# Reordering of the segment-0 attention loop on ScalarE, VectorE and TensorE, with the routing-rank matmuls moved to another PSUM bank

A Trainium2 kernel in raw Bass, reviewed for correctness before it was run.

## The reference

~~~python
import numpy as np
import jax
import jax.numpy as jnp
def _softmax(x, axis=-1):
    return jax.nn.softmax(x, axis=axis)
def _gelu(x):
    return jax.nn.gelu(x, approximate=True)
def _silu(x):
    return jax.nn.silu(x)
def _sigmoid(x):
    return jax.nn.sigmoid(x)
def _layernorm(x, axis=-1, eps=1e-05):
    m = jnp.mean(x, axis=axis, keepdims=True)
    v = jnp.var(x, axis=axis, keepdims=True)
    return (x - m) / jnp.sqrt(v + eps)
def _scatter_add(tgt, idx, src, axis=0):
    return tgt.at[idx].add(src)
def _segment_sum(src, seg, n):
    return jax.ops.segment_sum(src, seg, n)
kernel_name = 'mk_hybrid_d1_jaxref_r8_e7793c'
def setup_inputs(seed: int=0):
    np.random.seed(seed)
    _w = jnp.asarray
    def _L0_attn_a_setup():
        import jax, jax.numpy as jnp
        import numpy as np
        D_MODEL = 128
        D_QK = 128
        NUM_HEADS = 16
        HEAD_DIM = D_QK // NUM_HEADS
        V_DIM = D_MODEL // NUM_HEADS
        B, S = (2, 256)
        key = jax.random.key(seed)
        ks = jax.random.split(key, 9)
        sc = 0.02
        return {'x': jax.random.normal(ks[0], (B, S, D_MODEL), dtype=jnp.float32), 'Wqk': jax.random.normal(ks[1], (D_MODEL, 2 * D_QK), dtype=jnp.float32) * sc, 'bqk': jax.random.normal(ks[2], (2 * D_QK,), dtype=jnp.float32) * sc, 'Wv': jax.random.normal(ks[3], (D_MODEL, D_MODEL), dtype=jnp.float32) * sc, 'bv': jax.random.normal(ks[4], (D_MODEL,), dtype=jnp.float32) * sc, 'Wn': jax.random.normal(ks[5], (D_MODEL, NUM_HEADS), dtype=jnp.float32) * sc, 'bn': jax.random.normal(ks[6], (NUM_HEADS,), dtype=jnp.float32) * sc, 'Wo': jax.random.normal(ks[7], (D_MODEL, D_MODEL), dtype=jnp.float32) * sc, 'bo': jax.random.normal(ks[8], (D_MODEL,), dtype=jnp.float32) * sc}
    _L0_attn_a_in = _L0_attn_a_setup()
    def _L0_attn_b_setup():
        import jax, jax.numpy as jnp
        import numpy as np
        D_MODEL = 128
        N_HEADS = 16
        key = jax.random.key(seed)
        ks = jax.random.split(key, 9)
        B, L, D = (4, 256, D_MODEL)
        s = 1.0 / np.sqrt(D)
        return {'x': jax.random.normal(ks[0], (B, L, D), dtype=jnp.float32), 'wq': jax.random.normal(ks[1], (D, D), dtype=jnp.float32) * s, 'bq': jnp.zeros((D,), dtype=jnp.float32), 'wk': jax.random.normal(ks[2], (D, D), dtype=jnp.float32) * s, 'bk': jnp.zeros((D,), dtype=jnp.float32), 'wv': jax.random.normal(ks[3], (D, D), dtype=jnp.float32) * s, 'bv': jnp.zeros((D,), dtype=jnp.float32), 'wo': jax.random.normal(ks[4], (D, D), dtype=jnp.float32) * s, 'bo': jnp.zeros((D,), dtype=jnp.float32)}
    _L0_attn_b_in = _L0_attn_b_setup()
    def _L0_ffn_setup():
        import math
        import jax, jax.numpy as jnp
        from jax import lax
        import numpy as np
        E = 16
        K = 2
        CF = 1.25
        key = jax.random.key(seed)
        k0, k1, k2, k3, k4 = jax.random.split(key, 5)
        B, S, D, H = (2, 256, 128, 128)
        scale = 0.02
        return {'x': jax.random.normal(k0, (B, S, D), dtype=jnp.float32), 'router_w': jax.random.normal(k1, (D, E), dtype=jnp.float32) * scale, 'gate_w': jax.random.normal(k2, (E, D, H), dtype=jnp.float32) * scale, 'up_w': jax.random.normal(k3, (E, D, H), dtype=jnp.float32) * scale, 'down_w': jax.random.normal(k4, (E, H, D), dtype=jnp.float32) * scale}
    _L0_ffn_in = _L0_ffn_setup()
    _d = {'L0_attn_a_x': _L0_attn_a_in['x'], 'L0_attn_a_Wqk': _L0_attn_a_in['Wqk'], 'L0_attn_a_bqk': _L0_attn_a_in['bqk'], 'L0_attn_a_Wv': _L0_attn_a_in['Wv'], 'L0_attn_a_bv': _L0_attn_a_in['bv'], 'L0_attn_a_Wn': _L0_attn_a_in['Wn'], 'L0_attn_a_bn': _L0_attn_a_in['bn'], 'L0_attn_a_Wo': _L0_attn_a_in['Wo'], 'L0_attn_a_bo': _L0_attn_a_in['bo'], 'L0_attn_b_wq': _L0_attn_b_in['wq'], 'L0_attn_b_bq': _L0_attn_b_in['bq'], 'L0_attn_b_wk': _L0_attn_b_in['wk'], 'L0_attn_b_bk': _L0_attn_b_in['bk'], 'L0_attn_b_wv': _L0_attn_b_in['wv'], 'L0_attn_b_bv': _L0_attn_b_in['bv'], 'L0_attn_b_wo': _L0_attn_b_in['wo'], 'L0_attn_b_bo': _L0_attn_b_in['bo'], 'L0_ffn_router_w': _L0_ffn_in['router_w'], 'L0_ffn_gate_w': _L0_ffn_in['gate_w'], 'L0_ffn_up_w': _L0_ffn_in['up_w'], 'L0_ffn_down_w': _L0_ffn_in['down_w']}
    _x0 = _d['L0_attn_a_x']
    _d['L0_attn_a_x'] = jax.random.normal(jax.random.fold_in(jax.random.key(seed), 1), (16, 512, 128), dtype=_x0.dtype)
    del _x0
    return _d
def reference(L0_attn_a_x, L0_attn_a_Wqk, L0_attn_a_bqk, L0_attn_a_Wv, L0_attn_a_bv, L0_attn_a_Wn, L0_attn_a_bn, L0_attn_a_Wo, L0_attn_a_bo, L0_attn_b_wq, L0_attn_b_bq, L0_attn_b_wk, L0_attn_b_bk, L0_attn_b_wv, L0_attn_b_bv, L0_attn_b_wo, L0_attn_b_bo, L0_ffn_router_w, L0_ffn_gate_w, L0_ffn_up_w, L0_ffn_down_w):
    def _L0_attn_a_ref(x, Wqk, bqk, Wv, bv, Wn, bn, Wo, bo):
        import jax, jax.numpy as jnp
        import numpy as np
        D_MODEL = 128
        D_QK = 128
        NUM_HEADS = 16
        HEAD_DIM = D_QK // NUM_HEADS
        V_DIM = D_MODEL // NUM_HEADS
        B, S = (2, 256)
        b, s, _ = x.shape
        qk = x @ Wqk + bqk
        v = x @ Wv + bv
        n = x @ Wn + bn
        qk = qk.reshape(b, s, 2, NUM_HEADS, HEAD_DIM)
        q, k = (qk[:, :, 0], qk[:, :, 1])
        v = v.reshape(b, s, NUM_HEADS, V_DIM)
        scores = jnp.einsum('bthd,bshd->bhts', q, k)
        mask = jnp.tril(jnp.ones((s, s), dtype=scores.dtype))
        n_exp = jnp.exp(jnp.transpose(n, (0, 2, 1)))
        attn = scores * mask / n_exp[:, :, :, None]
        ctx = jnp.einsum('bhts,bshd->bthd', attn, v)
        ctx = ctx.reshape(b, s, D_MODEL)
        return ctx @ Wo + bo
    def _L0_attn_b_ref(x, wq, bq, wk, bk, wv, bv, wo, bo):
        import jax, jax.numpy as jnp
        import numpy as np
        D_MODEL = 128
        N_HEADS = 16
        B, L, D = x.shape
        H = N_HEADS
        d_k = D // H
        scale = 1.0 / np.sqrt(d_k).astype(np.float32)
        def proj(w, b):
            return (x @ w.T + b).reshape(B, L, H, d_k).transpose(0, 2, 1, 3)
        Q = proj(wq, bq)
        K = proj(wk, bk)
        V = proj(wv, bv)
        scores = jnp.einsum('bhqd,bhkd->bhqk', Q, K) * scale
        u = min(L, max(1, int(np.log(L))))
        top_u = jax.lax.top_k(scores.max(axis=-1), u)[1]
        q_sel = jnp.take_along_axis(Q, top_u[..., None], axis=2)
        attn = jax.nn.softmax(jnp.einsum('bhud,bhkd->bhuk', q_sel, K) * scale, axis=-1)
        ctx = jnp.einsum('bhuk,bhkd->bhud', attn, V)
        bi = jnp.arange(B)[:, None, None]
        hi = jnp.arange(H)[None, :, None]
        padded = jnp.zeros((B, H, L, d_k), dtype=x.dtype).at[bi, hi, top_u].set(ctx)
        out = padded.transpose(0, 2, 1, 3).reshape(B, L, D)
        return out @ wo.T + bo
    def _L0_ffn_ref(x, router_w, gate_w, up_w, down_w):
        import math
        import jax, jax.numpy as jnp
        from jax import lax
        import numpy as np
        E = 16
        K = 2
        CF = 1.25
        B, S, D = x.shape
        xf = x.reshape(-1, D)
        T = B * S
        capacity = max(1, math.ceil(T * K / E * CF))
        Cbuf = K * capacity
        logits = xf @ router_w
        probs = jax.nn.softmax(logits, axis=-1)
        w, idx = lax.top_k(probs, K)
        oh = jax.nn.one_hot(idx, E, dtype=w.dtype)
        rank = jnp.cumsum(oh, axis=0) - oh
        myrank = jnp.sum(rank * oh, axis=-1)
        keep = myrank < capacity
        w = jnp.where(keep, w, 0.0)
        flat_e = idx.reshape(-1)
        flat_w = w.reshape(-1)
        keep_f = keep.reshape(-1)
        tok = jnp.repeat(jnp.arange(T, dtype=jnp.int32), K)
        ohk = jax.nn.one_hot(flat_e, E, dtype=jnp.int32) * keep_f[:, None].astype(jnp.int32)
        pos = jnp.cumsum(ohk, axis=0) - ohk
        slot = jnp.sum(pos * ohk, axis=-1)
        e_idx = jnp.where(keep_f, flat_e, E)
        dispatch = jnp.full((E + 1, Cbuf), T, dtype=jnp.int32).at[e_idx, slot].set(tok)
        wbuf = jnp.zeros((E + 1, Cbuf), dtype=w.dtype).at[e_idx, slot].set(flat_w)
        dispatch = dispatch[:E]
        wbuf = wbuf[:E]
        x_pad = jnp.concatenate([xf, jnp.zeros((1, D), xf.dtype)], axis=0)
        xe = x_pad[dispatch]
        gate = jnp.einsum('ecd,edh->ech', xe, gate_w)
        up = jnp.einsum('ecd,edh->ech', xe, up_w)
        hidden = jax.nn.silu(gate) * up
        out = jnp.einsum('ech,ehd->ecd', hidden, down_w)
        out = out * wbuf[:, :, None]
        combined = jnp.zeros((T + 1, D), dtype=xf.dtype).at[dispatch.reshape(-1)].add(out.reshape(-1, D))
        return combined[:T].reshape(B, S, D)
    x = L0_attn_a_x
    x = x + _L0_attn_a_ref(_layernorm(x, axis=-1), L0_attn_a_Wqk, L0_attn_a_bqk, L0_attn_a_Wv, L0_attn_a_bv, L0_attn_a_Wn, L0_attn_a_bn, L0_attn_a_Wo, L0_attn_a_bo)
    x = x + _L0_ffn_ref(_layernorm(x, axis=-1), L0_ffn_router_w, L0_ffn_gate_w, L0_ffn_up_w, L0_ffn_down_w)
    x = x + _L0_attn_b_ref(_layernorm(x, axis=-1), L0_attn_b_wq, L0_attn_b_bq, L0_attn_b_wk, L0_attn_b_bk, L0_attn_b_wv, L0_attn_b_bv, L0_attn_b_wo, L0_attn_b_bo)
    x = x + _L0_ffn_ref(_layernorm(x, axis=-1), L0_ffn_router_w, L0_ffn_gate_w, L0_ffn_up_w, L0_ffn_down_w)
    return x
_drawn_inputs = setup_inputs
def setup_inputs(seed=0):
    import zlib
    import numpy as np
    out = dict(_drawn_inputs(seed))
    spreads = {'L0_attn_b_bq': (0.0, 0.609),
     'L0_attn_b_bk': (0.0, 0.601),
     'L0_attn_b_bv': (0.0, 0.743),
     'L0_attn_b_bo': (0.0, 0.1)}
    factors = {'L0_attn_a_bn': 8.0,
     'L0_attn_a_bo': 2.681,
     'L0_ffn_router_w': 8.0,
     'L0_ffn_gate_w': 8.0,
     'L0_ffn_up_w': 8.0,
     'L0_ffn_down_w': 8.0}
    for name, (base, spread) in spreads.items():
        noise = np.random.default_rng([zlib.crc32(name.encode()), seed]).standard_normal(out[name].shape)
        drawn = base * np.exp(spread * noise) if base else spread * noise
        out[name] = jnp.asarray(drawn.astype(out[name].dtype))
    for name, factor in factors.items():
        out[name] = (out[name] * factor).astype(out[name].dtype)
    return out
~~~

## The kernel before

This version passed the check below.

Parts that the change does not touch are left out, as marked.

~~~python
from contextlib import ExitStack
import concourse.bass as bass
from concourse import mybir
F32 = mybir.dt.float32
BF16 = mybir.dt.bfloat16
I32 = mybir.dt.int32
U32 = mybir.dt.uint32
ALU = mybir.AluOpType
ACT = mybir.ActivationFunctionType
AX = mybir.AxisListType
P = 128
D = 128
H = 16
DH = D // H
GH = 4
NG = H // GH
E = 16
K = 2
B = 16
SEQ = 512
TB = SEQ // P
T = B * SEQ
NT = T // P
CAP = -(-T * K * 5 // (E * 4))
UT = 2
UR = UT * P
SPAN = K * CAP + UR
GU = 2
GT = GU * UT
NX = 4
FIRST = (0, 0, B // 2)
LAST = (B, B // 2, B)
UNITS = tuple(-(-((b1 - b0) * SEQ * K // UR + E - 1) // (GU * NX)) * GU * NX for b0, b1 in zip(FIRST, LAST))
GRP = tuple(n // GU for n in UNITS)
GBASE = (0, GRP[0], GRP[0] + GRP[1])
TABLE = max(UNITS)
DUMMY = E * SPAN
UNSENT = DUMMY + UR
ZROW = tuple(n * UR for n in UNITS)
SEND2 = 3 * B // 2
MID = B // 2
TOPU = 6
QG = P // NG
UA = TB * NG
RING = 3
PAIRS = TB * H // 2
HALF = SEQ // 2
LOWEST = -3.0e38
SLOTU = 8
EPS = 1e-5
SCALE = float(DH) ** -0.5
CALLS = B + 3
LNMAX = -(-K * CAP // UR)
def build(nc, w, out):
    ctx = ExitStack()
    with ctx:
        def sb(name, shape, dt=F32):
            return ctx.enter_context(nc.sbuf_tensor(name, shape, dt))
        def pb(name):
            return ctx.enter_context(nc.psum_tensor(name, [P, 512], F32))
        def sem(name):
            return ctx.enter_context(nc.semaphore(name))
        dispA = nc.dram_tensor("dispA", [DUMMY + UR, D], F32).ap()
        dispB = nc.dram_tensor("dispB", [DUMMY + UR, D], F32).ap()
        disp = (dispA, dispA, dispB)
        ybuf0 = nc.dram_tensor("ybuf0", [ZROW[0] + P, D], F32).ap()
        ybufA = nc.dram_tensor("ybufA", [ZROW[1] + P, D], F32).ap()
        ybufB = nc.dram_tensor("ybufB", [ZROW[2] + P, D], F32).ap()
# ... lines 69 to 195 left out
        VSTEP = D + DH
# ... lines 197 to 212 left out
        pair = [ctx.enter_context(nc.psum_tensor(f"pair{i}", [P, 2, 512], F32)) for i in range(RING)]
# ... lines 214 to 231 left out
        WLOADS = 20
        def settle(eng):
            eng.sem_inc(s["settled"], 1)
        AHEAD = 16
# ... lines 236 to 265 left out
        BLANK = 16 * (5 + E)
        ZEROED = (16 * (5 + E), 16 * (5 + 3 * E), 16 * (5 + 3 * E))
# ... lines 268 to 272 left out
        def _(sp):
# ... lines 274 to 316 left out
            def experts(seg):
# ... lines 318 to 325 left out
                for h in range(2):
                    sp.wait_ge(s[f"sent{h}"], 16 * TB * K * (LAST[seg] + (B if seg else 0)) // 2)
                if seg == 1:
                    sp.wait_ge(s["bsc_done"], 2 * PAIRS * (B - 1))
# ... lines 330 to 361 left out
        def _(pool):
# ... lines 363 to 404 left out
            def send(g, i, h):
                pool.wait_ge(s["slots_ready"], g + 1)
                area = dispB if g >= SEND2 else dispA
                if g == SEND2:
                    pool.wait_ge(s["zeroed"], 16 * (5 + 2 * E))
                for j in range(TB):
                    for k in range(K):
                        pool.indirect_dma_start(
                            out=area, out_offset=bass.IndirectOffsetOnAxis(ap=sli[h][:, K * j + k:K * j + k + 1], axis=0),
                            in_=xnf[h][:, j, :], in_offset=None, bounds_check=DUMMY - 1, oob_is_err=False,
                        ).then_inc(s[f"sent{h}"], 16)
            def sent(i, h):
                pool.wait_ge(s[f"sent{h}"], (i + 1) * 16 * TB * K)
                pool.sem_inc(s["xnf_free"], 1)
            def fetch(g, h):
                pool.wait_ge(s["slg_ready"], g + 1)
                settle(pool)
                for j in range(TB * K):
                    pool.indirect_dma_start(
                        out=yg[h][:, j, :], out_offset=None, in_=ybuf[0 if g < B else 1 if g < SEND2 else 2],
                        in_offset=bass.IndirectOffsetOnAxis(ap=slg[h][:, j:j + 1], axis=0),
                    ).then_inc(s[f"got{h}"], 16)
# ... lines 427 to 445 left out
            def masked_v(b, h, c, first=False):
                pool.wait_ge(s["tok_ready"], 2 * b + 2)
                if not first:
                    pool.wait_ge(s["pv_done"], (b - 1) * UA + GH * (c + 1))
                dst = vm[:, c, :].rearrange("p (j x) -> p j x", x=VSTEP)[:, :, 0:D].rearrange(
                    "p j (g y) -> p j g y", y=GH * DH)[:, :, :, 0:DH]
                src = toks[h][:, c, D:2 * D].rearrange("p (g j d) -> p j g d", g=NG, j=GH)
                pool.tensor_copy(dst, src).then_inc(s["vm_ready"], 1)
            def attention_a(b, u, h, last=True, next=True, fetch=True, before=True):
# ... lines 455 to 492 left out
            def body(b, u, h, x, last=True, next=True, fetch_=True, before=True):
                if not next:
                    for g in range(NX):
                        copies(1, g)
# ... lines 497 to 508 left out
                if last:
                    normed(b - 1, b - 1 + B, xnf[1 - h], "ffn", 0, b + 2 + CALLS)
                if fetch_:
                    normed(b + 2, b + 2 + B, xnb[(x + 2) % 4], "att", int(last), b + 2 + CALLS)
# ... lines 513 to 516 left out
            for g in range(GRP[1]):
# ... lines 518 to 523 left out
                if g == 10:
                    normed(B - 1, 2 * B - 1, xnf[1], "ffn", 0, B + 2 + CALLS)
                if g == 15:
                    send(2 * B - 1, B - 1, 1)
# ... lines 528 to 537 left out
        def _(act):
# ... lines 539 to 542 left out
            act.wait_ge(s["wnr"], 2)
            def turned(n, kind, dst, src=bank[0]):
                act.wait_ge(s[kind + "_tp_done"], n + 1)
                act.activation(dst[:, :], src[:, :], ACT.Copy).then_inc(s[kind + "_xT_ready"], 1)
            def apply_norm(b, n, dst, kind, q, call):
                act.wait_ge(s["rstd_ready"], call + 1)
                if kind == "ffn":
                    act.wait_ge(s["xnf_free"], n + 1)
                for j in range(TB):
                    at = q * TB + j
                    last = act.activation(dst[:, j, :], xs[:, b * TB + j, :], ACT.Identity, bias=nmr[:, at:at + 1],
                                          scale=rstd[:, at:at + 1])
                last.then_inc(s[kind + "_xn_ready"], 1)
            def route_exp(g):
                act.wait_ge(s["lsub_done"], g + 1)
                act.activation(lexp[:, :, :], lsub[:, :, :], ACT.Exp).then_inc(s["lexp_done"], 1)
            act.wait_ge(s["consts3"], 1)
            def log_scale(b):
                act.wait_ge(s["n_done"], b + 1)
                act.activation(einv[:, :], bank[3][:, :], ACT.Exp, bias=cols[:, 2:3], scale=-1.0).then_inc(s["einv_ready"], 1)
            def keys_turns(b, h):
                act.wait_ge(s["k_done"], b + 1)
                act.activation(kTs[h][:, 0:SEQ], bank[3][:, :], ACT.Identity, bias=cols[:, 1:2]).then_inc(s["kT_ready"], 1)
                act.wait_ge(s["qT_ready"], b + 1)
                for j in range(GH):
                    last = act.activation(apart[h][:, j, :], qTs[h][:, :], ACT.Copy, scale=inturn[:, j:j + 1])
                last.then_inc(s["turns_ready"], 1)
            def context_a(b):
                act.wait_ge(s["pv_done"], b * UA + UA)
                act.activation(ctxT[:, :], bank[1][:, :], ACT.Copy).then_inc(s["ctxT_ready"], 1)
            def attention_a(b, u, h, last=True, next=True, fetch=True, before=True):
                if before:
                    route_exp(b - 2)
                if last:
                    context_a(b - 1)
                if next:
                    turned(b + 1, "att", xnT, bank[3])
                    log_scale(b + 1)
                if last:
                    apply_norm(b - 1, b - 1, xnf[1 - h], "ffn", 0, b + 2)
                if next:
                    keys_turns(b + 1, 1 - h)
                if fetch:
                    apply_norm(b + 2, b + 2, xna, "att", int(last), b + 2)
                if last:
                    turned(b - 1, "ffn", xfT)
            apply_norm(0, 0, xna, "att", 0, 0)
            turned(0, "att", xnT, bank[3])
            log_scale(0)
            keys_turns(0, 0)
            apply_norm(1, 1, xna, "att", 0, 1)
            each_batch_b(act, attention_a)
            route_exp(B - 2)
            context_a(B - 1)
            apply_norm(B - 1, B - 1, xnf[1], "ffn", 0, B + 2)
            turned(B - 1, "ffn", xfT)
            route_exp(B - 1)
            def experts(seg, pieces=None):
                base, G = GBASE[seg], GRP[seg]
                def xT(g):
                    act.wait_ge(s["xe_tp"], g + 1 + base)
                    act.activation(xeT[g % 2][:, :, :].rearrange("p j d -> p (j d)"), (bank[2] if seg else bank[0])[:, :],
                                   ACT.Copy).then_inc(s["xeT_ready"], 1)
                def silu(g):
                    act.wait_ge(s["gu_done"], g + 1 + base)
                    act.activation(sg[g % 2][:, :, :].rearrange("p j n -> p (j n)"), bank[3 + 2 * (g % 2)][:, :],
                                   ACT.Silu).then_inc(s["silu_done"], 1)
                def copies(g, ex):
                    act.wait_ge(s["y_done"], base + g - NX + 1)
                    for u in range(GU):
                        last = act.activation(unit_w[g % NX][:, u, :], f_w[:, bass.ds(ex[u], 1), :].rearrange("p a n -> p (a n)"),
                                              ACT.Copy)
                    last.then_inc(s["unit_w_act"], 1)
                if seg == 0:
                    clear_tails(act, seg, range(E // 2, E))
                xT(0)
                ex = ()
                for g in range(G):
                    if g + 1 < G:
                        xT(g + 1)
                    silu(g)
                    if seg == 2 and 2 <= g < G - 2:
# ... lines 625 to 662 left out
            def body(b, u, h, x, last=True, next=True, fetch=True, before=True):
                for n in range(PAIRS):
# ... lines 665 to 667 left out
                    if before and n == 5:
                        turned(b - 2 + B, "ffn", xfT)
                    if next and n == 7:
                        turned(b + 1 + B, "att", xnT)
                    if before and n == 9:
                        route_exp(b - 2 + B)
# ... lines 674 to 687 left out
            act.activation(voutb[:, :], bank[1][:, 0:D], ACT.Copy).then_inc(s["voutb_done"], 1)
            turned(B, "att", xnT)
            masked_q(0, 0)
            keys(0, 0)
            each_four(act, body)
            def pieces(g):
                if g == 0:
                    largest(B - 1)
                if g == 1:
                    turned(2 * B - 2, "ffn", xfT)
                if g == 2:
                    selected_x(B - 1)
# ... lines 700 to 706 left out
                if g == 12:
                    turned(2 * B - 1, "ffn", xfT)
                if g == 13:
                    route_exp(2 * B - 1)
# ... lines 711 to 713 left out
        def _(dve):
            dve.sem_inc(s["y_ready"], 1)
            dve.sem_inc(s["rk_done"], 1)
            dve.wait_ge(s["consts2"], 1)
            dve.tensor_reduce(headof[:, :], headpos[:, :, :], AX.X, ALU.add).then_inc(s["headof_done"], 1)
# ... lines 719 to 746 left out
            def newton(call, W, steps):
                for r in steps:
                    y, z = lny[r % 2], (lny[1 - r % 2] if r < 2 else rstd)
                    dve.wait_ge(s["rs"], call * 11 + 2 + 3 * r)
                    dve.tensor_tensor(lnt[:, 0:W], y[:, 0:W], y[:, 0:W], ALU.mult).then_inc(s["rs"], 1)
# ... lines 752 to 760 left out
            def norm(call, *batches, parts=range(5)):
                W = len(batches) * TB
# ... lines 763 to 773 left out
            def route_max(g, at):
# ... lines 775 to 778 left out
                dve.tensor_tensor(lsub[:, :, :], lg, lmax[:, :].unsqueeze(2).to_broadcast([P, TB, E]),
                                  ALU.subtract).then_inc(s["lsub_done"], 1)
            def route_best(g):
                dve.wait_ge(s["lexp_done"], g + 1)
                for j in range(TB):
                    last = dve.max(top8[:, j, :], lexp[:, j, :])
                last.then_inc(s["top_done"], 1)
                dve.tensor_reduce(lsum[:, :], lexp[:, :, :], AX.X, ALU.add).then_inc(s["lsum_done"], 1)
            def route_which(g):
                dve.wait_ge(s["top_done"], g + 1)
                for j in range(TB):
                    last = dve.max_index(top8i[:, j, :], top8[:, j, :], lexp[:, j, :])
                last.then_inc(s["topi_done"], 1)
            def route_choice(g):
                dve.wait_ge(s["lsum_done"], g + 1)
                dve.reciprocal(linv[:, :], lsum[:, :]).then_inc(s["linv_done"], 1)
# ... lines 795 to 802 left out
                last.then_inc(s["oneh_done"], 1)
            def route_counts(g):
                dve.wait_ge(s["oneh_done"], g + 1)
                dve.tensor_reduce(ohnew[:, :], oneh[:, :, :, :].rearrange("p t k e -> p (k e) t"), AX.X,
                                  ALU.add).then_inc(s["ohnew_done"], 1)
                dve.tensor_scalar(sbase[:, :, :], topf[:, :, :], float(SPAN), None, ALU.mult).then_inc(s["sbase_done"], 1)
                if g >= SEND2:
# ... lines 810 to 812 left out
                    dve.tensor_reduce(left[:, :, :].rearrange("p t k -> p (t k)"), leftoh[:, :, :], AX.X,
                                      ALU.add).then_inc(s["lefts"], 1)
            def route_top(g):
                route_best(g)
                route_which(g)
                route_choice(g)
                route_counts(g)
            def route_ranks(g, at):
                dve.wait_ge(s["rank_done"], g + 1)
                dve.tensor_tensor(rkoh[:, :, :], at[:, P:2 * P].rearrange("p (t e) -> p t e", e=E),
# ... lines 823 to 825 left out
                dve.wait_ge(s["rkoh_done"], g + 1)
                dve.tensor_reduce(rank[:, :, :].rearrange("p t k -> p (t k)"), rkoh[:, :, :], AX.X, ALU.add).then_inc(s["rk_done"], 1)
            def route_kept(b, g):
                dve.wait_ge(s["rk_done"], g + 2)
                if g >= SEND2:
                    dve.wait_ge(s["lefts"], 2 * (g - SEND2) + 2)
                    dve.tensor_tensor(keep[:, :, :], rank[:, :, :], left[:, :, :], ALU.is_lt)
                else:
                    dve.tensor_scalar(keep[:, :, :], rank[:, :, :], float(CAP), None, ALU.is_lt)
                dve.tensor_tensor(soff[:, :, :], rank[:, :, :], ksign[:, :, :], ALU.mult).then_inc(s["soff_done"], 1)
# ... lines 836 to 852 left out
            def route_rows(b, g, h, at):
                route_ranks(g, at)
                route_kept(b, g)
                route_slots(b, g, h)
            dve.wait_ge(s["w_in"], 16 * 13)
            def scaled_q(b, h):
                dve.wait_ge(s["einv_ready"], b + 1)
                dve.wait_ge(s["q_done"], b + 1)
                dve.scalar_tensor_tensor(out=qTs[h][:, :], in0=bank[0][:, :], scalar=cols[:, 0:1], in1=einv[:, :],
                                         op0=ALU.add, op1=ALU.mult).then_inc(s["qT_ready"], 1)
            def k_and_v(b, h, half):
                dve.wait_ge(s["kv_done"], 2 * b + half + 1)
                dve.tensor_tensor(toks[h][:, 2 * half:2 * half + 2, :], bank[3][:, :].rearrange("p (t n) -> p t n", t=2),
                                  a_kvb[:, :].unsqueeze(1).to_broadcast([P, 2, 2 * D]), ALU.add).then_inc(s["tok_ready"], 1)
            def masked_scores(b, n, first):
                if not (first and n < 2 * NG):
                    dve.wait_ge(s["pv_done"], b * UA + n - 2 * NG + 1)
                dve.wait_ge(s["sc_done"], b * UA + n + 1)
                dve.tensor_tensor(pT[n % (2 * NG)][:, :, :], bank[4 + n % 4].rearrange("p (j t) -> p j t", j=GH),
                                  causal[:, :].unsqueeze(1).to_broadcast([P, GH, P]), ALU.mult).then_inc(s["pT_ready"], 1)
            def masked_state(b, c):
                dve.wait_ge(s["state_done"], b * (TB - 1) + c + 1)
                dve.tensor_tensor(stm[c][:, :].rearrange("p (h d) -> p h d", h=H),
                                  bank[2][:, 0:D].rearrange("p (h d) -> p h d", h=H),
                                  headof[:, :].unsqueeze(2).to_broadcast([P, H, DH]), ALU.mult).then_inc(s["stm_ready"], 1)
            def residual_a(b):
                dve.wait_ge(s["bias_added"], b + 1)
                dve.wait_ge(s["o_done"], b + 1)
                xb = xs[:, tiles_of(b), :]
                dve.tensor_tensor(xb, xb, bank[0][:, :].rearrange("p (t d) -> p t d", t=TB), ALU.add).then_inc(s["x1_ready"], 1)
                dve.wait_ge(s["x1_ready"], b + 1)
            def attention_a(b, u, h, last=True, next=True, fetch=True, before=True):
                call = b + 2
                W = TB * (int(last) + int(fetch))
                if fetch:
                    dve.wait_ge(s[f"x_in{h}"], 16 * (u + 2))
                    fresh = batch_stats(int(last), b + 2)
                    if not last:
                        fresh.then_inc(s["stats"], 1)
                for g in range(NG):
                    masked_scores(b, g, not last)
                if before:
                    route_top(b - 2)
                masked_state(b, 0)
                if last:
                    residual_a(b - 1)
                    batch_stats(0, b - 1).then_inc(s["stats"], 1)
                for g in range(NG):
                    masked_scores(b, NG + g, not last)
                row_moments(call, W)
                newton(call, W, range(3))
                row_shift(call, W)
                if before:
                    route_ranks(b - 2, bank[0])
                for g in range(NG):
                    masked_scores(b, 2 * NG + g, not last)
                if next:
                    scaled_q(b + 1, 1 - h)
                masked_state(b, 1)
                if before:
                    route_kept(b - 2, b - 2)
                    route_slots(b - 2, b - 2, h)
                for g in range(NG):
                    masked_scores(b, 3 * NG + g, not last)
                if next:
                    k_and_v(b + 1, 1 - h, 0)
                masked_state(b, 2)
                if next:
                    k_and_v(b + 1, 1 - h, 1)
                if last:
                    route_max(b - 1, bank[0])
            dve.wait_ge(s["x_in0"], 16)
            norm(0, 0)
            scaled_q(0, 0)
            for half in range(2):
                k_and_v(0, 0, half)
            dve.wait_ge(s["x_in1"], 16)
            norm(1, 1)
            each_batch_b(dve, attention_a)
            b = B - 2
            route_top(b)
            route_rows(b, b, 0, bank[0])
            b = B - 1
            residual_a(b)
            norm(B + 2, b)
            route_max(b, bank[0])
            route_top(b)
            route_rows(b, b, 1, bank[0])
            links = [0]
            def link(ins):
                links[0] += 1
                ins.then_inc(s["tb"], 1)
                dve.wait_ge(s["tb"], links[0])
            def table_counts(seg, at):
                new = at[:, 0:K * E].rearrange("p (k e) -> p k e", k=K)
                dve.wait_ge(s["counts_done"], seg + 1)
                if seg == 2:
                    link(dve.tensor_tensor(cnt[:, :, :], new, capleft[:, :, :], ALU.min))
                else:
                    link(dve.tensor_scalar(cnt[:, :, :], new, float(CAP), None, ALU.min))
                dve.memset(ohsum[:, :], 0.0)
                dve.tensor_tensor(tailf[:, :], ebase[:, :], cnt[:, 1, :], ALU.add)
                link(dve.tensor_tensor(ntok[:, :], cnt[:, 0, :], cnt[:, 1, :], ALU.add))
                if seg == 1:
                    dve.tensor_scalar(capleft[:, :, :], cnt[:, :, :], -1.0, float(CAP), ALU.mult, ALU.add)
# ... lines 958 to 984 left out
            def table_slots(seg, part=range(3)):
                cols = slice(FIRST[seg] * TB * K, LAST[seg] * TB * K)
                n = (LAST[seg] - FIRST[seg]) * TB * K
                if 0 in part:
                    dve.wait_ge(s["w_ready"], LAST[seg] + (B if seg else 0))
                    link(dve.tensor_tensor(whose[:, 0:n, :], expt[:, cols].unsqueeze(2).to_broadcast([P, n, E]),
                                           eiota[:, :].unsqueeze(1).to_broadcast([P, n, E]), ALU.is_equal))
# ... lines 992 to 1093 left out
            def residual(b):
                dve.wait_ge(s["bias_added"], b + B + 1)
                dve.wait_ge(s["bo_done"], b + 1)
                xb = xs[:, tiles_of(b), :]
                dve.tensor_tensor(xb, xb, bank[1][:, :].rearrange("p (t d) -> p t d", t=TB), ALU.add).then_inc(s["x1_ready"], 1)
                dve.wait_ge(s["x1_ready"], b + B + 1)
            def body(b, u, h, x, last=True, next=True, fetch=True, before=True):
                for n in range(PAIRS):
# ... lines 1102 to 1118 left out
                    if before and n == 11:
                        route_top(b - 2 + B)
                    if last and n == 13:
                        selected_q(b - 1)
# ... lines 1123 to 1138 left out
                    if 28 <= n < 32:
                        norm(b + 2 + CALLS, *([b - 1] if last else []), *([b + 2] if fetch else []),
                             parts=((0,), (1,), (2,), (3,))[n - 28])
                    if n == 31:
                        if next:
                            dve.wait_ge(s["att_xn_ready"], b + B + 2)
                        if before:
                            dve.wait_ge(s["ffn_xn_ready"], b + B - 1)
                        norm(b + 2 + CALLS, *([b - 1] if last else []), *([b + 2] if fetch else []), parts=(4,))
            indices(1, 1)
            add_first(0, 0, 0)
# ... lines 1150 to 1160 left out
            def pieces(g):
# ... lines 1162 to 1168 left out
                if g == 3:
                    selected_q(b)
                    route_top(b - 1 + B)
                if g == 4:
                    selected_max(b)
# ... lines 1174 to 1188 left out
                if g == 14:
                    route_top(b + B)
                if g == 15:
                    route_rows(b, b + B, 1, bank[1])
# ... lines 1193 to 1212 left out
            EARLY = (GRP[2] - 4) // 3
# ... lines 1214 to 1223 left out
        def _(pe):
            def turn(n, kind, src, dst=bank[0]):
                pe.wait_ge(s[kind + "_xn_ready"], n + 1)
                for j in range(TB):
                    last = pe.transpose(dst[:, j * P:(j + 1) * P], src[:, j, :], ident[:, :])
                last.then_inc(s[kind + "_tp_done"], 1)
            def logits(g, lg):
                pe.wait_ge(s["ffn_xT_ready"], g + 1)
                for j in range(TB):
                    last = pe.matmul(lg[:, j * E:(j + 1) * E], xfT[:, j * P:(j + 1) * P], rt_w[:, :], start=True, stop=True)
                last.then_inc(s["logits_done"], 1)
            def ranks(g, lg):
                pe.wait_ge(s["oneh_done"], g + 1)
                KE = K * E
# ... lines 1238 to 1257 left out
            def project_kv(b, half):
                if half:
                    pe.wait_ge(s["tok_ready"], 2 * b + 1)
                else:
                    pe.wait_ge(s["kT_ready"], b + 1)
                for j in range(2):
# ... lines 1264 to 1267 left out
            def scores_a(b, h, c, first):
                if not (first and c == 0):
                    pe.wait_ge(s["pT_ready"], b * UA + NG * c)
                for g in range(NG):
                    at = slice(QG * g, QG * (g + 1))
                    pe.matmul(bank[4 + g][:, :].rearrange("p (j t) -> p j t", j=GH), kTs[h][at, c * P:(c + 1) * P],
                              apart[h][at, :, c * P:(c + 1) * P], start=True, stop=True).then_inc(s["sc_done"], 1)
            def state(b, h, c):
                if c:
                    pe.wait_ge(s["stm_ready"], b * (TB - 1) + c)
                else:
                    pe.wait_ge(s["tok_ready"], 2 * b + 2)
                pe.matmul(bank[2][:, 0:D], toks[h][:, c, 0:D], toks[h][:, c, D:2 * D], start=(c == 0), stop=True,
                          skip_group_check=True).then_inc(s["state_done"], 1)
            def values(b, h, c):
                if c:
                    pe.wait_ge(s["stm_ready"], b * (TB - 1) + c)
                    pe.matmul(bank[1][:, c * P:(c + 1) * P], stm[c - 1][:, :], qTs[h][:, c * P:(c + 1) * P],
                              start=True, stop=False, skip_group_check=True)
                pe.wait_ge(s["pT_ready"], b * UA + NG * (c + 1))
                pe.wait_ge(s["vm_ready"], b * TB + c + 1)
                for j in range(GH):
                    for g in range(NG):
                        at = QG * g
                        last = pe.matmul(bank[1][at:at + QG, c * P:(c + 1) * P], vm[:, c, j * P + at:j * P + at + QG],
                                         pT[c % 2 * NG + g][:, j, :], start=(c == 0 and j == 0), stop=(j == GH - 1),
                                         skip_group_check=True)
                        if j == GH - 1:
                            last.then_inc(s["pv_done"], 1)
            def out_a(b):
                pe.wait_ge(s["ctxT_ready"], b + 1)
                for j in range(TB):
                    last = pe.matmul(bank[0][:, j * D:(j + 1) * D], ctxT[:, j * P:(j + 1) * P], a_wo[:, :], start=True, stop=True)
                last.then_inc(s["o_done"], 1)
            def attention_a(b, u, h, last=True, next=True, fetch=True, before=True):
                pe.wait_ge(s["kT_ready"], b + 1)
                pe.wait_ge(s["turns_ready"], b + 1)
                scores_a(b, h, 0, not last)
                if last:
                    values(b - 1, 1 - h, TB - 1)
                state(b, h, 0)
                if next:
                    turn(b + 1, "att", xna, bank[3])
                if last:
                    if before:
                        pe.wait_ge(s["lsub_done"], b - 1)
                    out_a(b - 1)
                scores_a(b, h, 1, not last)
                if last:
                    pe.wait_ge(s["ctxT_ready"], b)
                values(b, h, 0)
                if next:
                    project_n(b + 1)
                if before:
                    pe.wait_ge(s["x1_ready"], b)
                    ranks(b - 2, bank[0])
                scores_a(b, h, 2, not last)
                state(b, h, 1)
                if next:
                    if before:
                        pe.wait_ge(s["rk_done"], b)
                    elif last:
                        pe.wait_ge(s["x1_ready"], b)
                    project_q(b + 1)
                values(b, h, 1)
                if next:
                    project_k(b + 1)
                scores_a(b, h, 3, not last)
                state(b, h, 2)
                if next:
                    project_kv(b + 1, 0)
                if last:
                    if next:
                        pe.wait_ge(s["qT_ready"], b + 2)
                    turn(b - 1, "ffn", xnf[1 - h])
                values(b, h, 2)
                if next:
                    project_kv(b + 1, 1)
                if last:
                    logits(b - 1, bank[0])
            turn(0, "att", xna, bank[3])
            project_n(0)
            project_q(0)
            project_k(0)
            for half in range(2):
                project_kv(0, half)
            each_batch_b(pe, attention_a)
            values(B - 1, 1, TB - 1)
            ranks(B - 2, bank[0])
            pe.wait_ge(s["rk_done"], B)
            out_a(B - 1)
            turn(B - 1, "ffn", xnf[1])
            logits(B - 1, bank[0])
            ranks(B - 1, bank[0])
            def counts(seg, at):
                pe.wait_ge(s["ohsum_done"], LAST[seg] + (B if seg else 0))
                pe.matmul(at[:, 0:K * E], onesb[:, :], ohsum[:, :], start=True, stop=True).then_inc(s["counts_done"], 1)
            def table_rows(seg, at):
                pe.wait_ge(s["tb"], 17 * seg + 11)
                for n, src in enumerate((trow, texpc)):
                    last = pe.matmul(at[0:1, n * TABLE:(n + 1) * TABLE], src[:, 0:1], ident[:, 0:TABLE], start=True, stop=True)
                last.then_inc(s["table_done"], 1)
            def experts(seg, pieces=None):
                base, G = GBASE[seg], GRP[seg]
                if seg == 0:
                    pe.wait_ge(s["w_in2"], 16 * 11)
                def turn_x(g):
                    r = g % NX
                    pe.wait_ge(s[f"xe_in{r}"], ((base + g) // NX + 1) * 16 * GU)
                    pe.wait_ge(s["xeT_ready"], g + base)
                    for j in range(GT):
                        last = pe.transpose((bank[2] if seg else bank[0])[:, j * P:(j + 1) * P], xe[r][:, j, :], ident[:, :])
                    last.then_inc(s["xe_tp"], 1)
                def gate_up(g):
                    h, r = g % 2, g % NX
                    pe.wait_ge(s["xeT_ready"], g + 1 + base)
                    pe.wait_ge(s["unit_w_ready"], min(g, NX - 1 if seg == 2 else g) + 1 + base)
                    if seg == 2 and g >= NX:
                        pe.wait_ge(s["unit_w_act"], g - NX + 1)
# ... lines 1387 to 1419 left out
            def scores(b, h, n, first):
                t, j, a = n // (H // 2), n % (H // 2) // 2, n % 2
                for q in range(2):
                    if n >= RING:
                        pe.wait_ge(s["bmax_done"], 2 * (b * PAIRS + n - RING) + q + 1)
                    elif not first:
                        pe.wait_ge(s["bmax_done"], 2 * (b * PAIRS - (PAIRS - 1 - n) % RING) + q - 1)
                    at = slice(QG * (2 * a + q), QG * (2 * a + q + 1))
# ... lines 1428 to 1472 left out
            def body(b, u, h, x, last=True, next=True, fetch=True, before=True):
                pe.wait_ge(s["bkT_ready"], b + 1)
                pe.wait_ge(s["kdiff_done"], b + 1)
                for n in range(PAIRS):
                    scores(b, h, n, not last)
                    if last and n == 3:
                        if before:
                            pe.wait_ge(s["rk_done"], b + B - 1)
                        if b == MID + 2:
                            pe.wait_ge(s["tables"], 3)
# ... lines 1483 to 1485 left out
                    if before and n == 5:
                        pe.wait_ge(s["mTs_done"], b)
                        turn(b - 2 + B, "ffn", xnf[h])
                    if before and n == 7:
                        logits(b - 2 + B, bank[1])
                    if next and n == 7:
                        if before:
                            pe.wait_ge(s["ffn_xT_ready"], b + B - 1)
                        elif last:
                            pe.wait_ge(s["mTs_done"], b)
                        turn(b + 1 + B, "att", xnb[(x + 1) % 4])
                    if last and n == 9:
                        if before:
# ... lines 1499 to 1512 left out
                    if before and n == 21:
                        if next:
                            pe.wait_ge(s["bkT_ready"], b + 2)
                        else:
                            pe.wait_ge(s["ffn_xT_ready"], b + B - 1)
                        ranks(b - 2 + B, bank[0])
                    if last and n == 21:
                        context_x(b - 1, xnb[(x - 1) % 4])
# ... lines 1521 to 1526 left out
                    if b in (MID + 1, MID + 2) and n == 29:
                        pe.wait_ge(s["rk_done"], b + B)
                        if b == MID + 1:
                            counts(1, bank[0])
                        else:
                            table_rows(1, bank[0])
            pe.wait_ge(s["vbias_done"], 1)
            pe.matmul(bank[1][:, 0:D], vbias[:, :], b_wo[:, :], start=True, stop=True).then_inc(s["vout_done"], 1)
            turn(B, "att", xnb[0])
            project_q(0)
            project_k(0)
            each_four(pe, body)
            def pieces(g):
                b = B - 1
                if g == 0:
                    pe.wait_ge(s["rk_done"], 2 * B - 1)
                    turn_largest(b, 1)
                if g == 1:
# ... lines 1545 to 1565 left out
                if g == 12:
                    pe.wait_ge(s["rk_done"], 2 * B)
                    turn(b + B, "ffn", xnf[1])
                if g == 13:
                    pe.wait_ge(s["x1_ready"], 2 * B)
                    logits(b + B, bank[1])
                if g == 15:
# ... lines 1573 to 1580 left out
_NAMES = {"x": "L0_attn_a_x", "a_Wv": "L0_attn_a_Wv", "a_bv": "L0_attn_a_bv",
# ... lines 1582 to 1585 left out
_TURNED = {"b_wqT": "L0_attn_b_wq", "b_wkT": "L0_attn_b_wk", "b_wvT": "L0_attn_b_wv", "b_woT": "L0_attn_b_wo"}
def kernel(**inputs):
# ... lines 1588 to 1595 left out
    w = {n: nc.dram_tensor("in_" + n, a.shape, mybir.dt.from_np(a.dtype), kind="ExternalInput").ap() for n, a in arrays.items()}
    out = nc.dram_tensor("out", (B, SEQ, D), F32, kind="ExternalOutput").ap()
# ... lines 1598 to 1601 left out
~~~

## The change

The change reschedules one trip of the first attention stage so that the masked-score chain, the next batch's projections and the routing of an earlier batch overlap better. Rank matmuls for batch `b - 2` leave `bank[0]` and use the upper columns of `bank[2]`, so `project_q` no longer waits for the ranks to be consumed. VectorE splits `route_top` into pieces spread between score chunks and reads the ranks near the end of the trip. ScalarE turns keys before normalising, and the FFN transpose moves to the end of TensorE's trip.

~~~diff
--- before.py
+++ after.py
@@ -577,16 +577,15 @@
                     context_a(b - 1)
                 if next:
                     turned(b + 1, "att", xnT, bank[3])
                     log_scale(b + 1)
+                if next:
+                    keys_turns(b + 1, 1 - h)
                 if last:
                     apply_norm(b - 1, b - 1, xnf[1 - h], "ffn", 0, b + 2)
-                if next:
-                    keys_turns(b + 1, 1 - h)
+                    turned(b - 1, "ffn", xfT)
                 if fetch:
                     apply_norm(b + 2, b + 2, xna, "att", int(last), b + 2)
-                if last:
-                    turned(b - 1, "ffn", xfT)
             apply_norm(0, 0, xna, "att", 0, 0)
             turned(0, "att", xnT, bank[3])
             log_scale(0)
             keys_turns(0, 0)
@@ -891,35 +890,40 @@
                         fresh.then_inc(s["stats"], 1)
                 for g in range(NG):
                     masked_scores(b, g, not last)
                 if before:
-                    route_top(b - 2)
+                    route_best(b - 2)
+                    route_which(b - 2)
                 masked_state(b, 0)
+                for g in range(NG):
+                    masked_scores(b, NG + g, not last)
                 if last:
                     residual_a(b - 1)
+                if before:
+                    route_choice(b - 2)
+                    route_counts(b - 2)
+                if last:
                     batch_stats(0, b - 1).then_inc(s["stats"], 1)
                 for g in range(NG):
-                    masked_scores(b, NG + g, not last)
+                    masked_scores(b, 2 * NG + g, not last)
+                masked_state(b, 1)
+                if next:
+                    scaled_q(b + 1, 1 - h)
                 row_moments(call, W)
                 newton(call, W, range(3))
                 row_shift(call, W)
+                if next:
+                    k_and_v(b + 1, 1 - h, 0)
+                for g in range(NG):
+                    masked_scores(b, 3 * NG + g, not last)
+                masked_state(b, 2)
                 if before:
-                    route_ranks(b - 2, bank[0])
-                for g in range(NG):
-                    masked_scores(b, 2 * NG + g, not last)
+                    route_ranks(b - 2, bank[2])
                 if next:
-                    scaled_q(b + 1, 1 - h)
-                masked_state(b, 1)
+                    k_and_v(b + 1, 1 - h, 1)
                 if before:
                     route_kept(b - 2, b - 2)
                     route_slots(b - 2, b - 2, h)
-                for g in range(NG):
-                    masked_scores(b, 3 * NG + g, not last)
-                if next:
-                    k_and_v(b + 1, 1 - h, 0)
-                masked_state(b, 2)
-                if next:
-                    k_and_v(b + 1, 1 - h, 1)
                 if last:
                     route_max(b - 1, bank[0])
             dve.wait_ge(s["x_in0"], 16)
             norm(0, 0)
@@ -1317,34 +1321,32 @@
                     pe.wait_ge(s["ctxT_ready"], b)
                 values(b, h, 0)
                 if next:
                     project_n(b + 1)
-                if before:
-                    pe.wait_ge(s["x1_ready"], b)
-                    ranks(b - 2, bank[0])
                 scores_a(b, h, 2, not last)
                 state(b, h, 1)
                 if next:
-                    if before:
-                        pe.wait_ge(s["rk_done"], b)
-                    elif last:
+                    if last:
                         pe.wait_ge(s["x1_ready"], b)
                     project_q(b + 1)
+                if before:
+                    ranks(b - 2, bank[2])
                 values(b, h, 1)
                 if next:
                     project_k(b + 1)
                 scores_a(b, h, 3, not last)
                 state(b, h, 2)
                 if next:
                     project_kv(b + 1, 0)
-                if last:
-                    if next:
-                        pe.wait_ge(s["qT_ready"], b + 2)
-                    turn(b - 1, "ffn", xnf[1 - h])
                 values(b, h, 2)
                 if next:
                     project_kv(b + 1, 1)
                 if last:
+                    if next:
+                        pe.wait_ge(s["qT_ready"], b + 2)
+                    else:
+                        pe.wait_ge(s["x1_ready"], b)
+                    turn(b - 1, "ffn", xnf[1 - h])
                     logits(b - 1, bank[0])
             turn(0, "att", xna, bank[3])
             project_n(0)
             project_q(0)
~~~

## The check

The check is the build for the chip, then a run in the instruction-level simulator with its race detector on. The run must end, and the outputs must be finite and agree with the reference within bounds. The ways it can end:

A. it passes
B. a data race: two accesses to the same memory (SBUF, PSUM or DRAM) that nothing orders, a PSUM bank conflict among them
C. a semaphore race: a wait that different increments can meet, or an increment or clear that is not ordered with a wait and can change what the wait sees
D. deadlock or hang: instructions wait on each other for ever, whether the build finds the cycle, the simulator stops, or the run times out
E. NaN or inf turns up in an output or on the way
F. wrong values: finite, but they differ from the reference by more than the check allows
G. a read of memory that was never written or still holds another tile's data, or an access out of bounds
H. the build refuses the kernel: no space, an operand or instruction that the hardware rules do not allow, or a check of the builder such as low-precision accumulation
I. the chip stops the program with an error

## The review, before the run

**`bank[2]`, the new sharing (least trusted).** Until now only `state` wrote this bank in the loop and only `masked_state` read it. TensorE now runs `state(b, h, 1)`, `project_q(b + 1)`, then `ranks(b - 2, bank[2])`.

VectorE reads `bank[2][:, 0:D]` in `masked_state(b, 1)` once `state_done` reaches `3b + 2`. The visible wait in `ranks` is `oneh_done >= b - 1`. That increment comes from `route_choice(b - 2)`, which VectorE executes before the four `masked_scores(b, 2 * NG + g)` and before `masked_state(b, 1)`.

The other waits on the path are too early as well. `x1_ready >= b` comes from `residual_a(b - 1)`, earlier still. `state(b, h, 1)` waits for `stm_ready >= 3b + 1`, which covers only `masked_state(b, 0)`. The wait that would order the pair is `stm_ready >= 3b + 2`, and it appears only in `state(b, h, 2)`, after `ranks`.

So from `b = 2` on, TensorE's rank write and VectorE's state read share a bank and all partitions with no order between them. The columns differ (128:256, judging by `route_ranks`, against 0:128). The Trainium skill's PSUM page says that collisions go by bank and quadrant, disjoint columns included. The old code guarded `bank[0]` on both sides, with `x1_ready` before `ranks` and `rk_done` before `project_q`. The kernel elsewhere waits on `rk_done` before `counts(1, bank[0])`, which writes only columns 0:32.

**Accumulation in the same bank.** `state` starts only at `c == 0`; `c = 1` and `c = 2` add to the earlier sum. The body of `ranks` is left out. In `bank[0]` it had to overwrite old columns, so at least one of its matmuls likely carries `start=True`. The same skill page says such a matmul clears the written-bits of the whole 2 KiB bank in the quadrants it writes.

`state(b, h, 2)` would then overwrite, and `stm[2]` would hold chunk 2 alone. Tokens 384 to 511 of batches 2 to 15 would lose chunks 0 and 1. A wait on `stm_ready` would not cure this second fault. It shows only in the final comparison, after an ordering check would have stopped the run.

**Rest of `bank[2]`.** `route_ranks` follows `masked_state(b, 2)`, so it is after `state(b, h, 2)`. `state(b + 1, h, 0)` waits for `tok_ready >= 2b + 4`, from `k_and_v(b + 1, ., 1)`, which now follows `route_ranks`. Safe.

**`bank[0]`.** `out_a` waits for `lsub_done`. `project_q` waits for `x1_ready >= b`. The FFN `turn` waits for `qT_ready >= b + 2`, or for `x1_ready` on the last trip. `logits` waits for `ffn_xT_ready`. Safe.

**`bank[3]` and `bank[1]`.** The chain turn, n, k, kv half 0, kv half 1 keeps its order. `context_a` still releases `bank[1]` before `values(b, h, 0)`. Safe.

**Deadlock.** `keys_turns` needs `project_k` and `scaled_q`; the latter now precedes `row_moments`. `k_and_v(.., 0)` needs `kT_ready`, and ScalarE now gives it before `apply_norm`. `project_kv(.., 1)` needs only `k_and_v(.., 0)`. The FFN `turn` needs `row_shift`, which is earlier on VectorE. No cycle is visible among these three engines. GpSimd's order around `send` and `masked_v` is hidden, and `slots_ready` now arrives at the end of the trip, so a small risk remains.

**`rstd` and `nmr` reuse.** The next call's writes follow `scaled_q` or `residual_a`. Both depend on PE work after `turn(.., "att")` or, on the last trip, `turn(.., "ffn")`, hence on the previous `apply_norm`. Safe.

**`xna`, `xfT`, `lexp`, `oneh`.** Reuse is covered by `att_tp_done`, `ffn_tp_done`, `lsub_done` and the `rank_done` wait. Increment counts per trip are unchanged; `rk_done` still reaches `b` after `route_ranks(b - 2)`.

**Shapes and memory use.** No tile, dtype or allocation changes.

Chances: A 8%, B 51%, C 2%, D 6%, E 1%, F 29%, G 1%, H 1%, I 1%.

Forecast: B.

## The result

The version failed with a data race.

~~~text
PsumBankConflict: PSUM bank conflict (core 0): DVE READ(pair0) and the earlier PE WRITE(pair0) both use PSUM bank 0, partitions 0-31, and nothing orders them: the earlier instruction is PE instruction #262 and engine DVE is only synchronized with PE instructions through #256. Two engines may not access one 2048-byte PSUM bank within the same 32-partition quadrant at the same time, reads included and whether or not their bytes overlap (here partitions 0-127 on PE and 0-127 on DVE): the bank is one single-ported RAM per partition and the hardware does not arbitrate. On trn2 the NEFF runs to completion and NRT reports TRAINIUM_NC_ERROR_TYPE_PSUM_COLLISION (NRT_EXEC_COMPLETED_WITH_ERR, code 1004), a colliding read can return corrupted data and a colliding Activation or DVE write is mostly dropped; measured for every pairing of a PE write, an Activation read or write and a DVE read or write in one block, clean across quadrants and across banks. Order the two with a semaphore wait, or put them on different banks. (neuron-cc's scheduler fences such pairs, in a pass concourse does not run; Tile serializes the accesses to each PSUM bank.)
Prior Instruction I-19891 :  PE Matmult out=[dt.float32@pair0_set+128:[[1024, 128], [1, 128]]] in=[dt.bfloat16@oneh_set:[[128, 128], [1, 128]], dt.bfloat16@before_set:[[128, 128], [1, 128]]] start_tensor_calc=False stop_tensor_calc=True tile_size=(128, 128) tile_position=(0, 0)  update:S[rank_done]++1
Current Instruction I-12263 : DVE TensorTensor wait:S[state_done]>=8 out=[dt.float32@stm1_set:[[128, 128], [1, 128]]] in=[dt.float32@pair0_set:[[1024, 128], [1, 128]], dt.float32@headof_set:[[16, 128], [1, 16], [0, 8]]] op=AluOpType.mult  update:S[stm_ready]++1
~~~

## The repair

A later version passed the same check. Against the failing version:

~~~diff
--- before.py
+++ after.py
@@ -897,33 +897,33 @@
                 for g in range(NG):
                     masked_scores(b, NG + g, not last)
                 if last:
                     residual_a(b - 1)
                 if before:
                     route_choice(b - 2)
                     route_counts(b - 2)
                 if last:
                     batch_stats(0, b - 1).then_inc(s["stats"], 1)
+                if before:
+                    route_ranks(b - 2, bank[0])
                 for g in range(NG):
                     masked_scores(b, 2 * NG + g, not last)
                 masked_state(b, 1)
                 if next:
                     scaled_q(b + 1, 1 - h)
                 row_moments(call, W)
                 newton(call, W, range(3))
                 row_shift(call, W)
                 if next:
                     k_and_v(b + 1, 1 - h, 0)
                 for g in range(NG):
                     masked_scores(b, 3 * NG + g, not last)
                 masked_state(b, 2)
-                if before:
-                    route_ranks(b - 2, bank[2])
                 if next:
                     k_and_v(b + 1, 1 - h, 1)
                 if before:
                     route_kept(b - 2, b - 2)
                     route_slots(b - 2, b - 2, h)
                 if last:
                     route_max(b - 1, bank[0])
             dve.wait_ge(s["x_in0"], 16)
             norm(0, 0)
@@ -1318,39 +1318,41 @@
                     out_a(b - 1)
                 scores_a(b, h, 1, not last)
                 if last:
                     pe.wait_ge(s["ctxT_ready"], b)
                 values(b, h, 0)
                 if next:
                     project_n(b + 1)
                 scores_a(b, h, 2, not last)
                 state(b, h, 1)
+                if before:
+                    pe.wait_ge(s["x1_ready"], b)
+                    ranks(b - 2, bank[0])
+                values(b, h, 1)
                 if next:
-                    if last:
+                    if before:
+                        pe.wait_ge(s["rk_done"], b)
+                    elif last:
                         pe.wait_ge(s["x1_ready"], b)
                     project_q(b + 1)
-                if before:
-                    ranks(b - 2, bank[2])
-                values(b, h, 1)
-                if next:
                     project_k(b + 1)
                 scores_a(b, h, 3, not last)
                 state(b, h, 2)
                 if next:
                     project_kv(b + 1, 0)
                 values(b, h, 2)
                 if next:
                     project_kv(b + 1, 1)
                 if last:
                     if next:
                         pe.wait_ge(s["qT_ready"], b + 2)
                     else:
-                        pe.wait_ge(s["x1_ready"], b)
+                        pe.wait_ge(s["rk_done"], b)
                     turn(b - 1, "ffn", xnf[1 - h])
                     logits(b - 1, bank[0])
             turn(0, "att", xna, bank[3])
             project_n(0)
             project_q(0)
             project_k(0)
             for half in range(2):
                 project_kv(0, half)
             each_batch_b(pe, attention_a)
~~~

## Which parts matter

Each of these was run through the same check:

- the repair without its part at lines 1347 to 1347 (from `pe.wait_ge(s["x1_ready"], b)`) of the failing version: passed the check
- only the part of the repair at lines 906 to 906 (from `for g in range(NG):`) of the failing version: failed with a data race ("RaceCondition: Single-core race (core 0) / READ(rkoh) without proper synchronization with prior op WRITE(rkoh) which is DVE instruction #215, but this READ is only synchronized with DVE instructions through #207. / Prior Instruction I-12324 : DVE TensorTensor wait:S[rank_done]>=1 out=[dt.float32@rkoh_set:[[128, 128], [1, 128]]] in=[dt.float32@pair0_set+128:[[1024, 128], [1, 128]], dt.bfloat16@oneh_set:[[128, 128], [1, 128]]] op=AluOpType.mult  update:S[rkoh_done]++1")
- only the part of the repair at lines 1327 to 1334 (from `if next:`) of the failing version: deadlocked ("DeadlockException: Deadlock detected! / simulate(): machine quiescent with 57 timeline(s) still parked — deadlock: /   core 0 I-12266: parked on SemWait { wait: SyncWait { sync_type: semaphore, id: 175, ant_name: Some("q_done"), wait_mode: sem_ge_imm, wait_value: Some(4), wait_reg: None }, receive_overhead_ns: 7 }")
- the repair without its part at lines 906 to 906 (from `for g in range(NG):`) of the failing version: deadlocked ("DeadlockException: Deadlock detected! / simulate(): machine quiescent with 57 timeline(s) still parked — deadlock: /   core 0 I-12266: parked on SemWait { wait: SyncWait { sync_type: semaphore, id: 175, ant_name: Some("q_done"), wait_mode: sem_ge_imm, wait_value: Some(4), wait_reg: None }, receive_overhead_ns: 7 }")
- the repair without its part at lines 919 to 920 (from `if before:`) of the failing version: read memory that it had not written, or went out of bounds ("RuntimeError: Attempt to read data for psum tensor pair0 (id: 1) accessed memory that's uninitialized")
- only the part of the repair at lines 919 to 920 (from `if before:`) of the failing version: failed with a data race, as before

## Why

**The fault.** The change moved TensorE's rank matmuls into the bank that holds the running state. TensorE's order in a trip became `state(b, h, 1)`, `project_q(b + 1)`, `ranks(b - 2, bank[2])`. VectorE reads that state later, in `masked_state(b, 1)`, from `bank[2][:, 0:D]`.

The tool's VectorE instruction waits for `state_done>=8` and writes `stm1_set`. With `b * (TB - 1) + c + 1` and `TB = 4`, 8 gives `b = 2`, `c = 1`. The TensorE instruction updates `rank_done` and writes `pair0_set+128`, so `bank[2]` is the first bank of `pair0`. In this trip it belongs to `ranks(0, bank[2])`.

**Why nothing orders them.** From TensorE's side, the printed wait in `ranks` is `oneh_done >= g + 1`, here 1. VectorE posts it at the end of `route_choice`. `route_counts`, `batch_stats`, four `masked_scores` and only then `masked_state(b, 1)` follow. The `x1_ready` wait is met earlier still, and `stm_ready >= 3b + 2` first appears in `state(b, h, 2)`, after `ranks`, and again in `values(b, h, 2)`.

From VectorE's side, `state_done>=8` covers TensorE through `state(2, h, 1)`, presumably #256. The rank write #262 lies beyond it. Columns 128 to 255 and 0 to 127 do not overlap, but the bank and all partitions are the same.

**The repair.** The TensorE part (lines 1327 to 1334) puts `ranks` back into `bank[0]`. `x1_ready` stands before it, and `rk_done` before `project_q` overwrites the bank. With the whole repair, `bank[2]` has only `state` and `masked_state` in the printed loop. That is a cure, not a silenced check.

VectorE's two parts must go with it:

- **TensorE part alone: deadlock.** In code order VectorE meets `scaled_q(3)`, which waits for `q_done` 4, before `route_ranks`. TensorE meets `rk_done >= 2` before `project_q(3)`, which posts that `q_done`. VectorE's wait is printed; TensorE's is inferred from the code.
- **Repair without line 906: the same parked wait.** The loop then has no `route_ranks` at all, so `rk_done` stays at its initial 1.
- **Line 906 alone: a race on `rkoh`.** `route_ranks` runs twice per trip, so the first call's `rkoh_done` satisfies the second call's wait. The bank conflict was not reported, which fits the first call's `rank_done` wait now standing ahead of `masked_state(b, 1)`.
- **Repair without lines 919 to 920: uninitialised `pair0`.** The leftover call reads columns that `ranks` no longer writes.
- **Lines 919 to 920 alone: race as before.** Removing the reader of the ranks does not touch the conflicting pair.

Line 1347 has nothing to do with the fault; the repair passes without it. On the last trip `values(b, h, 2)` already waits for `pT_ready` of the third score chunk. VectorE posts that after `route_ranks` in the repaired order.

**Not settled.** `state(b, h, 2)` uses `start=False`. If a rank matmul carries `start=True`, it would clear the written-bits of the whole bank and the earlier chunks would be lost. Only the last rank matmul is printed, with `start_tensor_calc=False`, and no run with ranks in `bank[2]` reached the comparison. Keeping `bank[2]` and adding a wait for `stm_ready >= 3b + 2` before `ranks` would order this pair. That is not run, and it would leave this question open.

## On a chip

Yes, whenever the two accesses fall in the same time window: the Trainium skill's PSUM page reports that TensorE writing and VectorE reading one bank and quadrant raise a collision even at disjoint columns. The run then completes with status 1004 and the colliding read mostly returns wrong data, which here would go into `stm[1]`. The tool message agrees on the status and says that a colliding read can return corrupted data.

## The review in hindsight

The review named the pair, the bank and the missing order, and forecast B. The deciding step was to place the `oneh_done` increment against the read: it comes from `route_choice(b - 2)`, "which VectorE executes before the four `masked_scores(b, 2 * NG + g)` and before `masked_state(b, 1)`". It then ruled out `x1_ready` by its place and the earlier `stm_ready` by value, and found a wait that would serve, `stm_ready >= 3b + 2`, behind `ranks` in TensorE's order. Its statement that this wait appears only in `state(b, h, 2)` is a slip: `values(b, h, 2)` has it too, later still. Its first affected trip, `b = 2`, matches `state_done>=8`.

It also did not let disjoint columns excuse the pair.

The second fault it described, cleared written-bits under `state(b, h, 2)`, remains unproven. It rested on an inference about a left-out body, and no run reached the point that would show it. No cycle was found among the three printed engines, and no deadlock showed before the run stopped at the race; the deadlocks seen came from partial repairs.

## What to carry to other kernels

When a matmul moves to another PSUM bank, list every reader and writer of the new bank and find a wait for each cross-engine pair, in both directions. Disjoint columns do not separate two engines, because the bank and quadrant collide as a whole. A semaphore that the other engine posts early in its trip does not cover its later read of the bank, so place the increment and the read in that engine's code order. When producer, consumer and bank move together, change all sides at once: partial repairs here gave deadlocks, a doubled call and an uninitialised read.
